# A change to a kernel

A Trainium2 kernel in Tile. Each change is traced through the code before it is run; then its result is given, and at the end why.

## The inputs

The reference program's inputs, by name, type and shape:

~~~text
x: float32 [2, 512, 1024]
ctx_4096: float32 [2, 1024, 1024]
g_xattn: float32 [1]
g_ffn: float32 [1]
L0_xattn_x1_scale: float32 [1]
L0_xattn_x1_zp: float32 [1]
L0_xattn_x2_scale: float32 [1]
L0_xattn_x2_zp: float32 [1]
L0_ffn_router_w: float32 [1024, 16]
L0_ffn_router_b: float32 [16]
L0_ffn_router_bias: float32 [16]
L0_ffn_ew1: float32 [16, 1024, 256]
L0_ffn_eb1: float32 [16, 256]
L0_ffn_ew2: float32 [16, 1024, 256]
L0_ffn_eb2: float32 [16, 256]
L0_ffn_ew3: float32 [16, 256, 1024]
L0_ffn_eb3: float32 [16, 1024]
L0_ffn_sw1: float32 [1024, 512]
L0_ffn_sb1: float32 [512]
L0_ffn_sw2: float32 [1024, 512]
L0_ffn_sb2: float32 [512]
L0_ffn_sw3: float32 [512, 1024]
L0_ffn_sb3: float32 [1024]
~~~

## The kernel

This version passes the check below.

~~~python
from contextlib import ExitStack
import concourse.bass as bass
import concourse.tile as tile
from concourse import mybir
from concourse.bass import ds, ts
from concourse.masks import make_identity
from concourse._compat import with_exitstack
F32 = mybir.dt.float32
F32R = mybir.dt.float32r
BF16 = mybir.dt.bfloat16
U8 = mybir.dt.uint8
I32 = mybir.dt.int32
AF = mybir.ActivationFunctionType
ALU = mybir.AluOpType
AX = mybir.AxisListType
P = 128
D = 1024
KD = D // P
B = 2
S = 512
TB = S // P
NT = B * TB
E = 16
G = 4
INTER = 256
EC = INTER // P
SC = 2 * INTER // P
EPS = 1e-5
LOWEST = -3.4028234663852886e38
@with_exitstack
def flamingo_block(
    ctx: ExitStack, tc: tile.TileContext,
    x, cx, scal, rw, rvec, hbias, ew1, ew2, ew3, eb3, sw1, sw2, sw3, sb3, out,
):
    nc = tc.nc
    xf = x.rearrange("b s d -> (b s) d")
    of = out.rearrange("b s d -> (b s) d")
    const = ctx.enter_context(tc.tile_pool(name="const", bufs=1))
    keep = ctx.enter_context(tc.tile_pool(name="keep", bufs=1))
    small = ctx.enter_context(tc.tile_pool(name="small", bufs=3))
    route = ctx.enter_context(tc.tile_pool(name="route", bufs=1))
    slabs = ctx.enter_context(tc.tile_pool(name="slabs", bufs=22))
    ps_mm = ctx.enter_context(tc.tile_pool(name="ps_mm", bufs=6, space=bass.MemoryType.PSUM))
    ps_tr = ctx.enter_context(tc.tile_pool(name="ps_tr", bufs=2, space=bass.MemoryType.PSUM))
    def slab(name, dtype, shape=(P, D)):
        return slabs.tile(list(shape), dtype, tag="slab", name=name)
    def bank(name, dtype=F32, shape=(P, 512)):
        return ps_mm.tile(list(shape), dtype, tag="mm", name=name)
    def tbank(name, dtype=F32, shape=(P, 512)):
        return ps_tr.tile(list(shape), dtype, tag="tr", name=name)
    sc_in = const.tile([P, 6], F32, name="sc_in")
    nc.sync.dma_start(sc_in, scal.partition_broadcast(P))
    X = [keep.tile([P, D], F32, name=f"X{t}") for t in range(NT)]
    def load_x(t, parts=1):
        for h in range(parts):
            cols = ts(h, D // parts)
            nc.sync.dma_start(X[t][:, cols], xf[ts(t, P), cols])
    def load_ctx(b, k):
        raw = slab(f"cr{b}_{k}", F32)
        nc.sync.dma_start(raw, cx[b, ts(k, P), :])
        return raw
    mhalf = const.tile([P, 1], F32, name="mhalf")
    nc.vector.memset(mhalf, -0.5)
    warm = const.tile([P, 1], F32, name="warm")
    nc.scalar.activation(warm, mhalf, AF.Silu)
    ident = const.tile([P, P], F32, name="ident")
    make_identity(nc, ident)
    ident_b = const.tile([P, P], BF16, name="ident_b")
    nc.scalar.copy(ident_b, ident)
    rs = const.tile([P, 4], F32, name="rs")
    nc.vector.reciprocal(rs, sc_in[:, 0:4])
    rs1, rs2 = rs[:, 0:1], rs[:, 2:3]
    nz = const.tile([P, 4], F32, name="nz")
    nc.vector.tensor_scalar(nz, sc_in[:, 0:4], -1.0, None, ALU.mult)
    z1c, z2c, nz1, nz2 = sc_in[:, 1:2], sc_in[:, 3:4], nz[:, 1:2], nz[:, 3:4]
    def row_norm(st, name):
        mv = small.tile([P, 2], F32, name=f"mv_{name}", tag="mv")
        nc.vector.bn_aggr(mv, st)
        ve = small.tile([P, 1], F32, name=f"ve_{name}", tag="ve")
        nc.gpsimd.tensor_scalar(ve, mv[:, 1:2], EPS, None, ALU.add)
        r = small.tile([P, 1], F32, name=f"r_{name}", tag="r")
        nc.gpsimd.tensor_tensor(r, ve, mhalf, ALU.pow)
        return mv[:, 0:1], r
    def row_stats(src, name):
        st = small.tile([P, 2, 6], F32, name=f"st_{name}", tag="st")
        for h in range(2):
            nc.vector.bn_stats(st[:, h, :], src[:, ts(h, 512)])
        return row_norm(st, name)
    def centre(eng, out, q8, nz):
        if eng == "act":
            nc.scalar.activation(out, q8, AF.Identity, bias=nz)
        elif eng == "dve":
            nc.vector.tensor_scalar(out, q8, nz, 1.0, ALU.add, ALU.mult)
        else:
            nc.gpsimd.tensor_scalar(out, q8, nz, 1.0, ALU.add, ALU.mult)
    xs_q, qs = {}, {}
    def qx_stats(t):
        m, r = row_stats(X[t], f"a{t}")
        a = small.tile([P, 1], F32, name=f"qa{t}", tag="qa")
        nc.gpsimd.tensor_mul(a, r, rs1)
        b = small.tile([P, 1], F32, name=f"qb{t}", tag="qb")
        nc.gpsimd.tensor_scalar(b, m, a, z1c, ALU.mult, ALU.subtract)
        xs_q[t] = a, b
    def qx_quant(t, eng8, eng):
        a, b = xs_q.pop(t)
        q8 = small.tile([P, D], U8, name=f"q8x{t}", tag="q8", bufs=4)
        if eng8 == "act":
            nb = small.tile([P, 1], F32, name=f"qn{t}", tag="qn")
            nc.gpsimd.tensor_scalar(nb, b, -1.0, None, ALU.mult)
            nc.scalar.activation(q8, X[t], AF.Identity, bias=nb, scale=a)
        else:
            nc.vector.tensor_scalar(q8, X[t], a, b, ALU.mult, ALU.subtract)
        qs[t] = small.tile([P, D], BF16, name=f"qx{t}", tag="w2k", bufs=3)
        centre(eng, qs[t], q8, nz1)
    def qx_turn(t, qT):
        q = qs.pop(t)
        pt = tbank(f"pq{t}", BF16, (P, KD, P))
        for k in range(KD):
            nc.tensor.transpose(pt[:, k, :], q[:, ts(k, P)], ident_b)
        nc.scalar.copy(qT, pt)
    def cx_quant(b, k, raw, cq, eng):
        q8 = small.tile([P, D], U8, name=f"q8c{b}_{k}", tag="q8", bufs=4)
        nc.vector.tensor_scalar(q8, raw, rs2, z2c, ALU.mult, ALU.add)
        centre(eng, cq, q8, nz2)
    def attn_acc(b, t):
        return [bank(f"at{b}_{t}_{h}") for h in range(2)]
    def attn_mm(acc, qT, cq, ks):
        for k in ks:
            for h in range(2):
                nc.tensor.matmul(acc[h], qT[:, k, :], cq[k][:, ts(h, 512)], start=(k == 0), stop=(k == KD - 1))
    xs_n, xns, pts = {}, {}, {}
    def ln_stats(i, acc):
        st = small.tile([P, 2, 6], F32, name=f"st_f{i}", tag="st")
        for h in range(2):
            xs = X[i][:, ts(h, 512)]
            nc.vector.scalar_tensor_tensor(xs, acc[h], cx_scale, xs, ALU.mult, ALU.add)
        for h in range(2):
            nc.vector.bn_stats(st[:, h, :], X[i][:, ts(h, 512)])
        m, r = row_norm(st, f"f{i}")
        nmr = small.tile([P, 1], F32, name=f"nmr{i}", tag="nmr")
        nc.gpsimd.tensor_scalar(nmr, m, r, -1.0, ALU.mult, ALU.mult)
        xs_n[i] = nmr, r
    def ln_norm(i):
        nmr, r = xs_n.pop(i)
        xns[i] = slab(f"xn{i}", F32)
        for h in range(2):
            nc.scalar.activation(xns[i][:, ts(h, 512)], X[i][:, ts(h, 512)], AF.Identity, bias=nmr, scale=r)
    def ln_turn(i):
        b, t = divmod(i, TB)
        for q in range(2):
            pt = tbank(f"px{i}_{q}", F32, (P, 4, P))
            for k in range(4):
                nc.tensor.transpose(pt[:, k, :], xns[i][:, ts(4 * q + k, P)], ident)
            nc.scalar.copy(XH[b][:, 4 * q : 4 * q + 4, ts(t, P)], pt)
            pts[i, q] = pt
    def ln_low(i):
        b, t = divmod(i, TB)
        for q in range(2):
            part = (slice(None), slice(4 * q, 4 * q + 4), ts(t, P))
            nc.vector.tensor_tensor(XL[b][part], pts.pop((i, q)), XH[b][part].bitcast(F32), ALU.subtract)
    def split_hi(name, raw):
        hi = slab(f"{name}h", F32R, raw.shape)
        nc.scalar.copy(hi, raw)
        return hi
    def split_lo(name, raw, hi, eng):
        lo = slab(f"{name}l", F32R, raw.shape)
        eng.tensor_tensor(lo, raw, hi.bitcast(F32), ALU.subtract)
        return lo
    def split(name, raw, eng):
        hi = split_hi(name, raw)
        return hi, split_lo(name, raw, hi, eng)
    def load_up(name, w1, w2, c):
        raws = []
        for n, w in (("a", w1), ("b", w2)):
            raw = slab(f"{name}{n}{c}r", F32, (P, KD, P))
            nc.sync.dma_start(raw, w(c))
            raws.append(raw)
        return raws
    def split_up(name, c, raws, eng):
        return [split(f"{name}{n}{c}", raw, eng) for n, raw in zip("ab", raws)]
    def up_mm(name, c, b, w, lo=0, n=S, i=(0, 1)):
        cols = slice(lo, lo + n)
        got = []
        for i in i:
            p = bank(f"{name}p{c}_{b}_{lo}_{i}")[:, :n]
            wh, wl = w[i]
            for wx, xx, first, last in ((wh, XH, True, False), (wh, XL, False, False), (wl, XH, False, True)):
                for k in range(KD):
                    nc.tensor.matmul(
                        p, wx[:, k, :], xx[b][:, k, cols], start=first and k == 0, stop=last and k == KD - 1
                    )
            got.append(p)
        return got
    def up_post(name, c, b, acc, b1, b2, hid, lo=0, n=S):
        hh, hl = hid
        out = slice(b * S + lo, b * S + lo + n)
        sa = small.tile([P, S], F32, name=f"{name}sa{c}_{b}_{lo}", tag="w2k", bufs=3)[:, :n]
        nc.scalar.activation(sa, acc[0], AF.Silu, bias=b1)
        nc.vector.scalar_tensor_tensor(sa, acc[1], b2, sa, ALU.add, ALU.mult)
        nc.scalar.copy(hh[:, out], sa)
        nc.vector.tensor_tensor(hl[:, out], sa, hh[:, out].bitcast(F32), ALU.subtract)
    def up(name, c, b, w, b1, b2, hid, lo=0, n=S):
        up_post(name, c, b, up_mm(name, c, b, w, lo, n), b1, b2, hid, lo, n)
    def load_down(name, w3, n):
        got = []
        for c in range(n):
            raw = slab(f"{name}d{c}r", F32)
            nc.sync.dma_start(raw, w3(c))
            got.append(split(f"{name}d{c}", raw, nc.vector))
        return got
    def down(name, t, hid, w3, scale):
        po = [bank(f"{name}po{t}_{h}") for h in range(2)]
        n = len(hid)
        for c, ((hh, hl), (wh, wl)) in enumerate(zip(hid, w3)):
            first, last = c == 0, c == n - 1
            for h in range(2):
                nc.tensor.matmul(po[h], hh[:, ts(t, P)], wh[:, ts(h, 512)], start=first, stop=False)
                nc.tensor.matmul(po[h], hh[:, ts(t, P)], wl[:, ts(h, 512)], start=False, stop=False)
            for h in range(2):
                nc.tensor.matmul(po[h], hl[:, ts(t, P)], wh[:, ts(h, 512)], start=False, stop=last)
        for h in range(2):
            xs = X[t][:, ts(h, 512)]
            nc.vector.scalar_tensor_tensor(xs, po[h], scale, xs, ALU.mult, ALU.add)
    def load_bias(name, row):
        bb = slab(f"{name}bias", F32)
        nc.sync.dma_start(bb, row)
        return bb
    def add_bias(t, bb, scale):
        nc.vector.scalar_tensor_tensor(X[t], bb, scale, X[t], ALU.mult, ALU.add)
    XH, XL = [None] * B, [None] * B
    sw1c = lambda c: sw1[:, ts(c, P)].rearrange("(k p) n -> p k n", p=P)
    sw2c = lambda c: sw2[:, ts(c, P)].rearrange("(k p) n -> p k n", p=P)
    lw = lambda c: load_up("s", sw1c, sw2c, c)
    hsh = []
    wsh = {}
    def new_hid(name):
        return (slab(f"{name}h", F32R), slab(f"{name}l", F32R))
    wr = {}
    NB = 2 * SC + 2 * E * EC
    br = const.tile([NB, P], F32, name="br")
    load_x(0, 2)
    load_x(1)
    raws = [load_ctx(0, k) for k in range(3)]
    load_x(2)
    raws += [load_ctx(0, k) for k in (3, 4)]
    load_x(3)
    raws += [load_ctx(0, k) for k in range(5, KD)]
    nc.sync.dma_start(br, hbias)
    wr[0] = lw(0)
    wr[1] = lw(1)
    load_x(4)
    load_x(5)
    tg = const.tile([P, 2], F32, name="tg")
    nc.scalar.activation(tg, sc_in[:, 4:6], AF.Tanh)
    cx_scale = const.tile([P, 1], F32, name="cx_scale")
    nc.vector.tensor_mul(cx_scale, sc_in[:, 0:1], sc_in[:, 2:3])
    nc.vector.tensor_mul(cx_scale, cx_scale, tg[:, 0:1])
    tgf = tg[:, 1:2]
    with tc.manual_schedule():
        qT = keep.tile([P, TB, KD, P], BF16, name="qT0", tag="xh1")
        cqa = keep.tile([P, KD, D], BF16, name="cq0", tag="xl1")
        cq = [cqa[:, k, :] for k in range(KD)]
        acc = {t: attn_acc(0, t) for t in range(2)}
        def cx0(k, eng):
            cx_quant(0, k, raws[k], cq[k], eng)
        def mm01(k):
            for t in range(2):
                attn_mm(acc[t], qT[:, t], cq, [k])
        qx_stats(0)
        qx_stats(1)
        qx_quant(0, "dve", "dve")
        qx_turn(0, qT[:, 0])
        qx_quant(1, "dve", "pool")
        cx0(0, "act")
        qx_turn(1, qT[:, 1])
        cx0(1, "pool")
        mm01(0)
        cx0(2, "pool")
        mm01(1)
        qx_stats(2)
        cx0(3, "act")
        mm01(2)
        qx_quant(2, "dve", "pool")
        mm01(3)
        cx0(4, "act")
        qx_stats(3)
        cx0(5, "act")
        mm01(4)
        mm01(5)
        cx0(6, "act")
        qx_turn(2, qT[:, 2])
        mm01(6)
        qx_quant(3, "dve", "pool")
        cx0(7, "dve")
        mm01(7)
        qx_turn(3, qT[:, 3])
        pbt = bank("pbt")[:, :NB]
        nc.tensor.transpose(pbt, br, ident[:NB, :NB])
        bT = const.tile([P, NB], F32, name="bT")
        nc.scalar.copy(bT, pbt)
        acc[2] = attn_acc(0, 2)
        attn_mm(acc[2], qT[:, 2], cq, range(KD))
        XH[0] = keep.tile([P, KD, S], F32R, name="XH0")
        XL[0] = keep.tile([P, KD, S], F32R, name="XL0")
        w0h = [split_hi(f"s{n}0", raw) for n, raw in zip("ab", wr[0])]
        ln_stats(0, acc[0])
        ln_norm(0)
        ln_stats(1, acc[1])
        ln_turn(0)
        acc[3] = attn_acc(0, 3)
        attn_mm(acc[3], qT[:, 3], cq, range(KD))
        ln_low(0)
        ln_norm(1)
        wsh[0] = [(hi, split_lo(f"s{n}0", raw, hi, nc.gpsimd)) for n, raw, hi in zip("ab", wr[0], w0h)]
        w1h = [split_hi(f"s{n}1", raw) for n, raw in zip("ab", wr[1])]
        ln_turn(1)
        ln_stats(2, acc[2])
        ln_low(1)
        ln_norm(2)
        w1a = w1h[0], split_lo("sa1", wr[1][0], w1h[0], nc.gpsimd)
        sb1c = lambda c: bT[:, c : c + 1]
        sb2c = lambda c: bT[:, SC + c : SC + c + 1]
        def sup(c, b, lo=0, n=S):
            up("s", c, b, wsh[c], sb1c(c), sb2c(c), hsh[c], lo, n)
        def sup_mm(c, b, lo, i=(0, 1)):
            return up_mm("s", c, b, wsh[c], lo, 256, i)
        def sup_post(c, b, lo, a):
            up_post("s", c, b, a, sb1c(c), sb2c(c), hsh[c], lo, 256)
        hsh.append(new_hid("sh0"))
        hsh.append(new_hid("sh1"))
        qT = keep.tile([P, TB, KD, P], BF16, name="qT1", tag="xh1")
        cqa = keep.tile([P, KD, D], BF16, name="cq1", tag="xl1")
        cq1 = [cqa[:, k, :] for k in range(KD)]
        raws = [load_ctx(1, k) for k in range(KD)]
        load_x(6)
        load_x(7)
        wr[2] = lw(2)
        def cx1(k, eng):
            cx_quant(1, k, raws[k], cq1[k], eng)
        a0 = sup_mm(0, 0, 0, (0,))
        ln_turn(2)
        a0 += sup_mm(0, 0, 0, (1,))
        ln_stats(3, acc[3])
        ln_low(2)
        ln_norm(3)
        wsh[1] = [w1a, (w1h[1], split_lo("sb1", wr[1][1], w1h[1], nc.gpsimd))]
        qx_stats(4)
        cx1(0, "pool")
        ln_turn(3)
        ln_low(3)
        sup_post(0, 0, 0, a0)
        a1 = sup_mm(1, 0, 0)
        qx_quant(4, "act", "pool")
        cx1(1, "act")
        cx1(2, "pool")
        qx_stats(5)
        qx_turn(4, qT[:, 0])
        sup_post(1, 0, 0, a1)
        a2 = sup_mm(0, 0, 256)
        qx_quant(5, "act", "pool")
        cx1(3, "act")
        cx1(4, "pool")
        qx_stats(6)
        cx1(5, "act")
        qx_turn(5, qT[:, 1])
        qx_quant(6, "act", "pool")
        qx_stats(7)
        sup_post(0, 0, 256, a2)
        a3 = sup_mm(1, 0, 256)
        cx1(6, "pool")
        cx1(7, "dve")
        sup_post(1, 0, 256, a3)
        w2h = [split_hi(f"s{n}2", raw) for n, raw in zip("ab", wr[2])]
        w2a = w2h[0], split_lo("sa2", wr[2][0], w2h[0], nc.gpsimd)
        qx_quant(7, "act", "pool")
        qx_turn(6, qT[:, 2])
        rwf = const.tile([P, KD, E], F32, name="rwf")
        nc.sync.dma_start(rwf, rw.rearrange("(k p) e -> p k e", p=P))
        rb2 = const.tile([2 * E, 1], F32, name="rb2")
        nc.gpsimd.memset(rb2, 0.0)
        nc.sync.dma_start(rb2[0:E], rvec[0:E].unsqueeze(1))
        rbi = const.tile([P, E], F32, name="rbi")
        nc.sync.dma_start(rbi, rvec[E : 2 * E].partition_broadcast(P))
        rws = slab("rws", F32R, (P, KD, P))
        nc.gpsimd.memset(rws.bitcast(F32), 0.0)
        nc.scalar.copy(rws[:, :, 0:E], rwf)
        nc.vector.tensor_tensor(rws[:, :, E : 2 * E], rwf, rws[:, :, 0:E].bitcast(F32), ALU.subtract)
        fold = const.tile([2 * E, E], F32, name="fold")
        nc.gpsimd.tensor_add(fold, ident[: 2 * E, :E], ident[: 2 * E, E : 2 * E])
        ones = const.tile([P, P], F32, name="ones")
        nc.gpsimd.memset(ones, 1.0)
        tie_i = const.tile([P, E], I32, name="tie_i")
        nc.gpsimd.iota(tie_i, pattern=[[-1, E]], base=E, channel_multiplier=0)
        tie = const.tile([P, E], F32, name="tie")
        nc.gpsimd.tensor_copy(tie, tie_i)
        lowest = const.tile([P, NT * E], F32, name="lowest")
        nc.gpsimd.memset(lowest, LOWEST)
        for t in (4, 5):
            acc[t] = attn_acc(1, t)
            attn_mm(acc[t], qT[:, t - TB], cq1, range(KD))
        qx_turn(7, qT[:, 3])
        wsh[2] = [w2a, (w2h[1], split_lo("sb2", wr[2][1], w2h[1], nc.gpsimd))]
        ln_stats(4, acc[4])
        ln_norm(4)
        acc[6] = attn_acc(1, 6)
        attn_mm(acc[6], qT[:, 2], cq1, range(KD))
        ln_stats(5, acc[5])
        acc[7] = attn_acc(1, 7)
        attn_mm(acc[7], qT[:, 3], cq1, range(KD))
        ln_stats(6, acc[6])
        XH[1] = keep.tile([P, KD, S], F32R, name="XH1", tag="xh1")
        XL[1] = keep.tile([P, KD, S], F32R, name="XL1", tag="xl1")
        hsh.append(new_hid("sh2"))
        ln_turn(4)
        ln_norm(5)
        ln_norm(6)
        ln_low(4)
        ln_stats(7, acc[7])
        a0 = sup_mm(2, 0, 0, (0,))
        ln_turn(5)
        ln_low(5)
        ln_norm(7)
        a0 += sup_mm(2, 0, 0, (1,))
        ln_turn(6)
        ln_low(6)
        sup_post(2, 0, 0, a0)
        a0 = sup_mm(2, 0, 256, (0,))
        ln_turn(7)
        ln_low(7)
        a0 += sup_mm(2, 0, 256, (1,))
        sup_post(2, 0, 256, a0)
    lT = slab("lT", F32)[: 2 * E]
    for b in range(B):
        pl = bank(f"pl{b}")
        for k in range(KD):
            nc.tensor.matmul(pl, rws[:, k, :], XH[b][:, k, :], start=(k == 0), stop=False)
            nc.tensor.matmul(pl, rws[:, k, :], XL[b][:, k, :], start=False, stop=(k == KD - 1))
        nc.scalar.activation(lT[:, ts(b, S)], pl[: 2 * E], AF.Identity, bias=rb2)
    sup(0, 1)
    plt = tbank("plt", F32, (P, NT, E))
    for t in range(NT):
        nc.tensor.matmul(plt[:, t, :], lT[:, ts(t, P)], fold, start=True, stop=True)
    sup(1, 1)
    def rt(name, shape=(P, NT, E), dtype=F32):
        return route.tile(list(shape), dtype, name=name, tag="big" if shape == (P, NT, E) else name, bufs=8 if shape == (P, NT, E) else 1)
    def over(v, n=E):
        return v.unsqueeze(2).to_broadcast([P, NT, n])
    mx = rt("mx", (P, NT))
    nc.vector.tensor_reduce(mx, plt, AX.X, ALU.max)
    ex = rt("ex")
    nc.vector.tensor_tensor(ex, plt, over(mx), ALU.subtract)
    nc.scalar.activation(ex, ex, AF.Exp)
    sm = rt("sm", (P, NT))
    nc.vector.tensor_reduce(sm, ex, AX.X, ALU.add)
    nc.vector.reciprocal(sm, sm)
    score = rt("score")
    nc.vector.tensor_mul(score, ex, over(sm))
    nc.vector.tensor_add(score, score, rbi.unsqueeze(1).to_broadcast([P, NT, E]))
    def first_max(name, v, n):
        m = rt(f"{name}m", (P, NT))
        nc.vector.tensor_reduce(m, v, AX.X, ALU.max)
        o = rt(f"{name}o", (P, NT, n))
        nc.vector.tensor_tensor(o, v, over(m, n), ALU.is_equal)
        order = tie[:, E - n :].unsqueeze(1).to_broadcast([P, NT, n])
        nc.vector.tensor_mul(o, o, order)
        nc.vector.tensor_reduce(m, o, AX.X, ALU.max)
        nc.vector.tensor_tensor(o, order, over(m, n), ALU.is_equal)
        return o
    low = lowest.rearrange("p (t e) -> p t e", e=E)
    gm = rt("gm", (P, NT, G))
    nc.vector.tensor_reduce(gm, score.rearrange("p t (g e) -> p t g e", g=G), AX.X, ALU.max)
    go = first_max("g1", gm, G)
    nc.vector.copy_predicated(gm, go.bitcast(I32), low[:, :, :G])
    go2 = first_max("g2", gm, G)
    nc.vector.tensor_add(go, go, go2)
    kept = rt("kept")
    nc.vector.tensor_copy(
        kept.rearrange("p t (g e) -> p t g e", g=G), go.unsqueeze(3).to_broadcast([P, NT, G, E // G])
    )
    masked = rt("masked")
    nc.vector.tensor_copy(masked, low)
    nc.vector.copy_predicated(masked, kept.bitcast(I32), score)
    sel = first_max("e1", masked, E)
    nc.vector.copy_predicated(masked, sel.bitcast(I32), low)
    sel2 = first_max("e2", masked, E)
    nc.vector.tensor_add(sel, sel, sel2)
    gate = rt("gate")
    nc.vector.tensor_mul(gate, score, sel)
    gs, hb = [], []
    eid = []
    def count_experts():
        pcn = tbank("pcn", F32, (P, NT, E))
        nc.tensor.matmul(pcn, ones, sel, start=True, stop=True)
        cnt = rt("cnt", (P, E))
        nc.vector.tensor_reduce(cnt, pcn.rearrange("p t e -> p e t"), AX.X, ALU.add)
        key = rt("key", (P, E))
        nc.vector.scalar_tensor_tensor(key, cnt, 0.0, tie, ALU.is_gt, ALU.mult)
        k8 = rt("k8", (P, 8))
        nc.vector.max(k8, key)
        idf = rt("idf", (P, 8))
        nc.vector.tensor_scalar(idf, k8, -1.0, float(E), ALU.mult, ALU.add)
        idi = rt("idi", (P, 8), I32)
        nc.vector.tensor_scalar(idi, idf, float(E - 1), None, ALU.min)
        for j in range(2):
            oh = rt(f"oh{j}", (P, E))
            nc.vector.tensor_scalar(oh, tie, k8[:, j : j + 1], None, ALU.is_equal)
            gj = rt(f"gj{j}")
            nc.vector.tensor_mul(gj, gate, oh.unsqueeze(1).to_broadcast([P, NT, E]))
            gv = rt(f"gv{j}", (P, NT))
            nc.vector.tensor_reduce(gv, gj, AX.X, ALU.add)
            nc.vector.tensor_scalar(gv, gv, tgf, None, ALU.mult)
            gs.append(gv)
            bs = rt(f"bs{j}", (P, 2, EC, E))
            nc.vector.tensor_mul(
                bs, bT[:, 2 * SC :].rearrange("p (w e c) -> p w c e", w=2, c=EC),
                oh.unsqueeze(1).unsqueeze(1).to_broadcast([P, 2, EC, E]),
            )
            bv = rt(f"bv{j}", (P, 2, EC))
            nc.vector.tensor_reduce(bv, bs, AX.X, ALU.add)
            hb.append(bv)
        eid.extend([nc.sync.value_load(idi[0:1, j : j + 1], min_val=0, max_val=E - 1) for j in range(2)])
    wsh[3] = split_up("s", 3, lw(3), nc.vector)
    hsh.append(new_hid("sh3"))
    sup(2, 1)
    count_experts()
    for b in range(B):
        sup(3, b)
    w3s = load_down("s", lambda c: sw3[ts(c, P), :], SC)
    bias_s = load_bias("s", sb3.partition_broadcast(P))
    for t in range(NT):
        add_bias(t, bias_s, tgf)
    def expert(j, e, bv, last):
        wc = lambda w: (lambda c: w[ds(e, 1), :, ts(c, P)].rearrange("o (k p) n -> p (o k) n", p=P))
        hid = []
        for c in range(EC):
            w = split_up(f"e{j}", c, load_up(f"e{j}", wc(ew1), wc(ew2), c), nc.vector)
            hid.append(new_hid(f"e{j}h{c}"))
            if c == EC - 1:
                bb = load_bias(f"e{j}", eb3[ds(e, 1), :].rearrange("o d -> (o d)").partition_broadcast(P))
                for t in range(NT):
                    add_bias(t, bb, gs[j][:, t : t + 1])
            for b in range(B):
                up(f"e{j}", c, b, w, bv[:, 0, c : c + 1], bv[:, 1, c : c + 1], hid[c])
        w3 = load_down(f"e{j}", lambda c: ew3[ds(e, 1), ts(c, P), :].rearrange("o p d -> (o p) d"), EC)
        for t in range(NT):
            down(f"e{j}", t, hid, w3, gs[j][:, t : t + 1])
            if last:
                for h in range(2):
                    nc.sync.dma_start(of[ts(t, P), ts(h, 512)], X[t][:, ts(h, 512)])
    for t in range(NT):
        down("s", t, hsh, w3s, tgf)
    for j in range(2):
        expert(j, eid[j], hb[j], j == 1)
_OUTS = [((2, 512, 1024), "float32")]
def _pack(i):
    import numpy as _np
    cat = lambda *names: _np.concatenate([_np.asarray(i[n]).reshape(-1) for n in names])
    return [
        i["x"],
        i["ctx_4096"],
        cat("L0_xattn_x1_scale", "L0_xattn_x1_zp", "L0_xattn_x2_scale", "L0_xattn_x2_zp", "g_xattn", "g_ffn"),
        i["L0_ffn_router_w"],
        cat("L0_ffn_router_b", "L0_ffn_router_bias"),
        cat("L0_ffn_sb1", "L0_ffn_sb2", "L0_ffn_eb1", "L0_ffn_eb2").reshape(-1, P),
        i["L0_ffn_ew1"],
        i["L0_ffn_ew2"],
        i["L0_ffn_ew3"],
        i["L0_ffn_eb3"],
        i["L0_ffn_sw1"],
        i["L0_ffn_sw2"],
        i["L0_ffn_sw3"],
        i["L0_ffn_sb3"],
    ]
def kernel(**inputs):
    import numpy as _np
    import concourse.bacc as _bacc
    import concourse.tile as _tile
    from concourse import mybir as _mybir
    from concourse.bass_utils import run_bass_kernel_spmd as _run
    nc = _bacc.Bacc("TRN2", target_bir_lowering=False, num_devices=1)
    arrays, args = {}, []
    for n, a in enumerate(_pack(inputs)):
        a = _np.ascontiguousarray(a)
        arrays[f"in_{n}_dram"] = a
        args.append(nc.dram_tensor(f"in_{n}_dram", a.shape, _mybir.dt.from_np(a.dtype), kind="ExternalInput").ap())
    for i, (shape, dtype) in enumerate(_OUTS):
        dt = _mybir.dt.from_np(_np.dtype(dtype))
        args.append(nc.dram_tensor(f"out_{i}_dram", shape, dt, kind="ExternalOutput").ap())
    with _tile.TileContext(nc) as tc:
        flamingo_block(tc, *args)
    r = _run(nc, [arrays], core_ids=[0])
    got = tuple(r.results[0][f"out_{i}_dram"] for i in range(len(_OUTS)))
    return got[0]
~~~

## The check

Each version is built for the chip and then run in the instruction-level simulator with its race detector on. The run must end, and the outputs must be finite and agree with the reference within bounds. A version can fail by a data race, a semaphore race, a deadlock, NaN or inf, wrong values, a read of memory that it has not written, or a refusal by the build. The simulator fills memory that was never written with NaN and refuses most reads of bytes that still belong to an earlier tile. Tile gives a tile its slot at its first write; tiles of one tag take their slots in the order in which the code first writes them, while other ready work may be reordered; a deadlock over slots is found when the kernel is built.

## Change 1, to the kernel above

~~~diff
--- before.py
+++ after.py
@@ -72,6 +72,10 @@
     rs1, rs2 = rs[:, 0:1], rs[:, 2:3]
     nz = const.tile([P, 4], F32, name="nz")
     nc.vector.tensor_scalar(nz, sc_in[:, 0:4], -1.0, None, ALU.mult)
+    z8 = const.tile([P, 4], U8, name="z8")
+    nc.vector.tensor_copy(z8, sc_in[:, 0:4])
+    zodd = const.tile([P, 4], F32, name="zodd")
+    nc.vector.tensor_tensor(zodd, z8, sc_in[:, 0:4], ALU.is_equal)
     z1c, z2c, nz1, nz2 = sc_in[:, 1:2], sc_in[:, 3:4], nz[:, 1:2], nz[:, 3:4]
     def row_norm(st, name):
         mv = small.tile([P, 2], F32, name=f"mv_{name}", tag="mv")
@@ -370,10 +374,10 @@
         cx1(6, "pool")
         cx1(7, "dve")
         sup_post(1, 0, 256, a3)
+        qx_quant(7, "dve", "pool")
+        qx_turn(6, qT[:, 2])
         w2h = [split_hi(f"s{n}2", raw) for n, raw in zip("ab", wr[2])]
         w2a = w2h[0], split_lo("sa2", wr[2][0], w2h[0], nc.gpsimd)
-        qx_quant(7, "act", "pool")
-        qx_turn(6, qT[:, 2])
         rwf = const.tile([P, KD, E], F32, name="rwf")
         nc.sync.dma_start(rwf, rw.rearrange("(k p) e -> p k e", p=P))
         rb2 = const.tile([2 * E, 1], F32, name="rb2")
@@ -429,33 +433,25 @@
         ln_low(7)
         a0 += sup_mm(2, 0, 256, (1,))
         sup_post(2, 0, 256, a0)
-    lT = slab("lT", F32)[: 2 * E]
-    for b in range(B):
-        pl = bank(f"pl{b}")
-        for k in range(KD):
-            nc.tensor.matmul(pl, rws[:, k, :], XH[b][:, k, :], start=(k == 0), stop=False)
-            nc.tensor.matmul(pl, rws[:, k, :], XL[b][:, k, :], start=False, stop=(k == KD - 1))
-        nc.scalar.activation(lT[:, ts(b, S)], pl[: 2 * E], AF.Identity, bias=rb2)
-    sup(0, 1)
-    plt = tbank("plt", F32, (P, NT, E))
-    for t in range(NT):
-        nc.tensor.matmul(plt[:, t, :], lT[:, ts(t, P)], fold, start=True, stop=True)
-    sup(1, 1)
     def rt(name, shape=(P, NT, E), dtype=F32):
-        return route.tile(list(shape), dtype, name=name, tag="big" if shape == (P, NT, E) else name, bufs=8 if shape == (P, NT, E) else 1)
+        full = shape == (P, NT, E)
+        return route.tile(list(shape), dtype, name=name, tag="full" if full else name, bufs=8 if full else 1)
     def over(v, n=E):
         return v.unsqueeze(2).to_broadcast([P, NT, n])
-    mx = rt("mx", (P, NT))
-    nc.vector.tensor_reduce(mx, plt, AX.X, ALU.max)
-    ex = rt("ex")
-    nc.vector.tensor_tensor(ex, plt, over(mx), ALU.subtract)
-    nc.scalar.activation(ex, ex, AF.Exp)
-    sm = rt("sm", (P, NT))
-    nc.vector.tensor_reduce(sm, ex, AX.X, ALU.add)
-    nc.vector.reciprocal(sm, sm)
-    score = rt("score")
-    nc.vector.tensor_mul(score, ex, over(sm))
-    nc.vector.tensor_add(score, score, rbi.unsqueeze(1).to_broadcast([P, NT, E]))
+    def router_logits():
+        lT = slab("lT", F32)[: 2 * E]
+        for b in range(B):
+            pl = bank(f"pl{b}")
+            for k in range(KD):
+                nc.tensor.matmul(pl, rws[:, k, :], XH[b][:, k, :], start=(k == 0), stop=False)
+                nc.tensor.matmul(pl, rws[:, k, :], XL[b][:, k, :], start=False, stop=(k == KD - 1))
+            nc.scalar.activation(lT[:, ts(b, S)], pl[: 2 * E], AF.Identity, bias=rb2)
+        return lT
+    def router_turn(lT):
+        plt = tbank("plt", F32, (P, NT, E))
+        for t in range(NT):
+            nc.tensor.matmul(plt[:, t, :], lT[:, ts(t, P)], fold, start=True, stop=True)
+        return plt
     def first_max(name, v, n):
         m = rt(f"{name}m", (P, NT))
         nc.vector.tensor_reduce(m, v, AX.X, ALU.max)
@@ -466,70 +462,73 @@
         nc.vector.tensor_reduce(m, o, AX.X, ALU.max)
         nc.vector.tensor_tensor(o, order, over(m, n), ALU.is_equal)
         return o
-    low = lowest.rearrange("p (t e) -> p t e", e=E)
-    gm = rt("gm", (P, NT, G))
-    nc.vector.tensor_reduce(gm, score.rearrange("p t (g e) -> p t g e", g=G), AX.X, ALU.max)
-    go = first_max("g1", gm, G)
-    nc.vector.copy_predicated(gm, go.bitcast(I32), low[:, :, :G])
-    go2 = first_max("g2", gm, G)
-    nc.vector.tensor_add(go, go, go2)
-    kept = rt("kept")
-    nc.vector.tensor_copy(
-        kept.rearrange("p t (g e) -> p t g e", g=G), go.unsqueeze(3).to_broadcast([P, NT, G, E // G])
-    )
-    masked = rt("masked")
-    nc.vector.tensor_copy(masked, low)
-    nc.vector.copy_predicated(masked, kept.bitcast(I32), score)
-    sel = first_max("e1", masked, E)
-    nc.vector.copy_predicated(masked, sel.bitcast(I32), low)
-    sel2 = first_max("e2", masked, E)
-    nc.vector.tensor_add(sel, sel, sel2)
-    gate = rt("gate")
-    nc.vector.tensor_mul(gate, score, sel)
-    gs, hb = [], []
-    eid = []
-    def count_experts():
+    key = route.tile([P, E], F32, name="key")
+    gate = route.tile([P, NT, E], F32, name="gate")
+    n_chosen = route.tile([P, 1], I32, name="n_chosen")
+    def choose(plt):
+        mx = rt("mx", (P, NT))
+        nc.vector.tensor_reduce(mx, plt, AX.X, ALU.max)
+        ex = rt("ex")
+        nc.vector.tensor_tensor(ex, plt, over(mx), ALU.subtract)
+        nc.scalar.activation(ex, ex, AF.Exp)
+        sm = rt("sm", (P, NT))
+        nc.vector.tensor_reduce(sm, ex, AX.X, ALU.add)
+        nc.vector.reciprocal(sm, sm)
+        score = rt("score")
+        nc.vector.tensor_mul(score, ex, over(sm))
+        nc.vector.tensor_add(score, score, rbi.unsqueeze(1).to_broadcast([P, NT, E]))
+        low = lowest.rearrange("p (t e) -> p t e", e=E)
+        gm = rt("gm", (P, NT, G))
+        nc.vector.tensor_reduce(gm, score.rearrange("p t (g e) -> p t g e", g=G), AX.X, ALU.max)
+        go = first_max("g1", gm, G)
+        nc.vector.copy_predicated(gm, go.bitcast(I32), low[:, :, :G])
+        go2 = first_max("g2", gm, G)
+        nc.vector.tensor_add(go, go, go2)
+        kept = rt("kept")
+        nc.vector.tensor_copy(
+            kept.rearrange("p t (g e) -> p t g e", g=G), go.unsqueeze(3).to_broadcast([P, NT, G, E // G])
+        )
+        masked = rt("masked")
+        nc.vector.tensor_copy(masked, low)
+        nc.vector.copy_predicated(masked, kept.bitcast(I32), score)
+        sel = first_max("e1", masked, E)
+        nc.vector.copy_predicated(masked, sel.bitcast(I32), low)
+        sel2 = first_max("e2", masked, E)
+        nc.vector.tensor_add(sel, sel, sel2)
+        nc.vector.tensor_mul(gate, score, sel)
+        return sel
+    def count(sel):
         pcn = tbank("pcn", F32, (P, NT, E))
         nc.tensor.matmul(pcn, ones, sel, start=True, stop=True)
         cnt = rt("cnt", (P, E))
         nc.vector.tensor_reduce(cnt, pcn.rearrange("p t e -> p e t"), AX.X, ALU.add)
-        key = rt("key", (P, E))
-        nc.vector.scalar_tensor_tensor(key, cnt, 0.0, tie, ALU.is_gt, ALU.mult)
-        k8 = rt("k8", (P, 8))
-        nc.vector.max(k8, key)
-        idf = rt("idf", (P, 8))
-        nc.vector.tensor_scalar(idf, k8, -1.0, float(E), ALU.mult, ALU.add)
-        idi = rt("idi", (P, 8), I32)
-        nc.vector.tensor_scalar(idi, idf, float(E - 1), None, ALU.min)
-        for j in range(2):
-            oh = rt(f"oh{j}", (P, E))
-            nc.vector.tensor_scalar(oh, tie, k8[:, j : j + 1], None, ALU.is_equal)
-            gj = rt(f"gj{j}")
-            nc.vector.tensor_mul(gj, gate, oh.unsqueeze(1).to_broadcast([P, NT, E]))
-            gv = rt(f"gv{j}", (P, NT))
-            nc.vector.tensor_reduce(gv, gj, AX.X, ALU.add)
-            nc.vector.tensor_scalar(gv, gv, tgf, None, ALU.mult)
-            gs.append(gv)
-            bs = rt(f"bs{j}", (P, 2, EC, E))
-            nc.vector.tensor_mul(
-                bs, bT[:, 2 * SC :].rearrange("p (w e c) -> p w c e", w=2, c=EC),
-                oh.unsqueeze(1).unsqueeze(1).to_broadcast([P, 2, EC, E]),
-            )
-            bv = rt(f"bv{j}", (P, 2, EC))
-            nc.vector.tensor_reduce(bv, bs, AX.X, ALU.add)
-            hb.append(bv)
-        eid.extend([nc.sync.value_load(idi[0:1, j : j + 1], min_val=0, max_val=E - 1) for j in range(2)])
-    wsh[3] = split_up("s", 3, lw(3), nc.vector)
-    hsh.append(new_hid("sh3"))
-    sup(2, 1)
-    count_experts()
-    for b in range(B):
-        sup(3, b)
-    w3s = load_down("s", lambda c: sw3[ts(c, P), :], SC)
-    bias_s = load_bias("s", sb3.partition_broadcast(P))
-    for t in range(NT):
-        add_bias(t, bias_s, tgf)
-    def expert(j, e, bv, last):
+        nc.vector.tensor_scalar(cnt, cnt, 0.0, None, ALU.is_gt)
+        nc.vector.tensor_mul(key, cnt, tie)
+        n = rt("n", (P, 1))
+        nc.vector.tensor_reduce(n, cnt, AX.X, ALU.add)
+        nc.vector.tensor_copy(n_chosen, n)
+    def next_expert(j):
+        m = rt(f"m{j}", (P, 1))
+        nc.vector.tensor_reduce(m, key, AX.X, ALU.max)
+        ei = rt(f"ei{j}", (P, 1), I32)
+        nc.vector.tensor_scalar(ei, m, -1.0, float(E), ALU.mult, ALU.add)
+        oh = rt(f"oh{j}", (P, E))
+        nc.vector.tensor_scalar(oh, tie, m, None, ALU.is_equal)
+        nc.vector.scalar_tensor_tensor(key, key, m, key, ALU.is_lt, ALU.mult)
+        gj = rt(f"gj{j}")
+        nc.vector.tensor_mul(gj, gate, oh.unsqueeze(1).to_broadcast([P, NT, E]))
+        gv = rt(f"gv{j}", (P, NT))
+        nc.vector.tensor_reduce(gv, gj, AX.X, ALU.add)
+        nc.vector.tensor_scalar(gv, gv, tgf, None, ALU.mult)
+        bs = rt(f"bs{j}", (P, 2, EC, E))
+        nc.vector.tensor_mul(
+            bs, bT[:, 2 * SC :].rearrange("p (w e c) -> p w c e", w=2, c=EC),
+            oh.unsqueeze(1).unsqueeze(1).to_broadcast([P, 2, EC, E]),
+        )
+        bv = rt(f"bv{j}", (P, 2, EC))
+        nc.vector.tensor_reduce(bv, bs, AX.X, ALU.add)
+        return nc.sync.value_load(ei[0:1, 0:1], min_val=0, max_val=E - 1), gv, bv
+    def expert(j, e, gv, bv, store):
         wc = lambda w: (lambda c: w[ds(e, 1), :, ts(c, P)].rearrange("o (k p) n -> p (o k) n", p=P))
         hid = []
         for c in range(EC):
@@ -538,19 +537,90 @@
             if c == EC - 1:
                 bb = load_bias(f"e{j}", eb3[ds(e, 1), :].rearrange("o d -> (o d)").partition_broadcast(P))
                 for t in range(NT):
-                    add_bias(t, bb, gs[j][:, t : t + 1])
+                    add_bias(t, bb, gv[:, t : t + 1])
             for b in range(B):
                 up(f"e{j}", c, b, w, bv[:, 0, c : c + 1], bv[:, 1, c : c + 1], hid[c])
         w3 = load_down(f"e{j}", lambda c: ew3[ds(e, 1), ts(c, P), :].rearrange("o p d -> (o p) d"), EC)
         for t in range(NT):
-            down(f"e{j}", t, hid, w3, gs[j][:, t : t + 1])
-            if last:
-                for h in range(2):
-                    nc.sync.dma_start(of[ts(t, P), ts(h, 512)], X[t][:, ts(h, 512)])
-    for t in range(NT):
-        down("s", t, hsh, w3s, tgf)
+            down(f"e{j}", t, hid, w3, gv[:, t : t + 1])
+            if store:
+                store_x(t)
+    def store_x(t):
+        for h in range(2):
+            nc.sync.dma_start(of[ts(t, P), ts(h, 512)], X[t][:, ts(h, 512)])
+    def shared_down(hid):
+        w3 = load_down("s", lambda c: sw3[ts(c, P), :], SC)
+        bb = load_bias("s", sb3.partition_broadcast(P))
+        for t in range(NT):
+            add_bias(t, bb, tgf)
+        for t in range(NT):
+            down("s", t, hid, w3, tgf)
+    lT = router_logits()
+    sup(0, 1)
+    plt = router_turn(lT)
+    sup(1, 1)
+    sel = choose(plt)
+    wsh[3] = split_up("s", 3, lw(3), nc.vector)
+    hsh.append(new_hid("sh3"))
+    sup(2, 1)
+    count(sel)
+    chosen = [next_expert(j) for j in range(2)]
+    for b in range(B):
+        sup(3, b)
+    shared_down(hsh)
     for j in range(2):
-        expert(j, eid[j], hb[j], j == 1)
+        expert(j, *chosen[j], j == 1)
+    def attention_exact(b):
+        cqs = []
+        for k in range(KD):
+            c = load_ctx(b, k)
+            q8 = small.tile([P, D], U8, name=f"q8g{b}_{k}", tag="q8", bufs=4)
+            nc.vector.tensor_scalar(q8, c, rs2, z2c, ALU.mult, ALU.add)
+            nc.vector.tensor_scalar(c, q8, z2c, None, ALU.subtract)
+            cqs.append(c)
+        for t in range(TB):
+            i = b * TB + t
+            load_x(i)
+            qx_stats(i)
+            a, nb = xs_q.pop(i)
+            q8 = small.tile([P, D], U8, name=f"q8y{i}", tag="q8", bufs=4)
+            nc.vector.tensor_scalar(q8, X[i], a, nb, ALU.mult, ALU.subtract)
+            q = slab(f"qy{i}", F32)
+            nc.vector.tensor_scalar(q, q8, z1c, None, ALU.subtract)
+            qT = slab(f"qyT{i}", F32, (P, KD, P))
+            for h in range(2):
+                pt = tbank(f"pqy{i}_{h}", F32, (P, 4, P))
+                for k in range(4):
+                    nc.tensor.transpose(pt[:, k, :], q[:, ts(4 * h + k, P)], ident)
+                nc.scalar.copy(qT[:, 4 * h : 4 * h + 4, :], pt)
+            acc = attn_acc(b, t)
+            attn_mm(acc, qT, cqs, range(KD))
+            ln_stats(i, acc)
+            ln_norm(i)
+            ln_turn(i)
+            ln_low(i)
+    zi = rt("zi", (P, 1), I32)
+    nc.vector.tensor_tensor(zi, zodd[:, 1:2], zodd[:, 3:4], ALU.mult)
+    z_fit = nc.values_load(zi[0:1, 0:1], min_val=0, max_val=1)
+    with tc.If(z_fit < 1):
+        for b in range(B):
+            attention_exact(b)
+        count(choose(router_turn(router_logits())))
+        hid = []
+        for c in range(SC):
+            wsh[c] = split_up("s", c, lw(c), nc.vector)
+            hid.append(new_hid(f"sh{c}"))
+            for b in range(B):
+                up("s", c, b, wsh[c], sb1c(c), sb2c(c), hid[c])
+        shared_down(hid)
+        for j in range(2):
+            expert(j, *next_expert(j), j == 1)
+    n_exp = nc.values_load(n_chosen[0:1, 0:1], min_val=2, max_val=E)
+    with tc.If(n_exp > 2):
+        with tc.For_i(2, n_exp):
+            expert(2, *next_expert(2), False)
+        for t in range(NT):
+            store_x(t)
 _OUTS = [((2, 512, 1024), "float32")]
 def _pack(i):
     import numpy as _np
~~~

### Trace

1. The hunks, in order.
- Hunk 1 adds `z8` (U8, [128,4]) and `zodd` (F32, [128,4]) in `const`, both from `sc_in[:, 0:4]` on VectorE.
- Hunk 2 moves `qx_quant(7, ...)` and `qx_turn(6, ...)` ahead of `w2h`/`w2a`, and moves tile 7's quantisation from "act" to "dve". Tags touched: `q8`, `qn`, `w2k`, `tr`, `slab`.
- Hunk 3 wraps the router in `router_logits` and `router_turn`. The `route` tag "big" becomes "full", still 8 slots.
- Hunk 4 makes `key`, `gate`, `n_chosen` lasting tiles, adds `choose`, `count`, `next_expert`, and passes `gv` into `expert`.
- Hunk 5 adds `store_x`, `shared_down`, the main call order, `attention_exact`, `tc.If(z_fit < 1)`, and `tc.If(n_exp > 2)` around `tc.For_i(2, n_exp)`.

2. Hunk 1. `sc_in` is written by the first DMA. `tensor_tensor(zodd, z8, sc_in[:, 0:4], ALU.is_equal)` has two SBUF inputs, both from partition 0, so the different-quadrant hang cannot arise. Column 1 is x1_zp and column 3 is x2_zp. `zi = zodd[:,1] * zodd[:,3]` is 1 when both zero points are whole numbers in 0..255, otherwise 0. That lies inside `min_val=0, max_val=1`.

3. Hunk 2. `qx_quant(7)` pops `xs_q[7]`, which `qx_stats(7)` set earlier. `qx_turn(6)` pops `qs[6]`, set by `qx_quant(6, "act", "pool")`. The "dve" form computes X·a − b. The "act" form computed X·a + nb with nb = −b, which is the same value up to rounding.
Do the 3 `w2k` slots still suffice? At this point `qx6`, the `sa` tile of `sup_post(1, 0, 256, a3)` and `qx7` are held. That `sa` has all its readers written earlier, so `qx7` has a slot: 3 of 3. The order inside the tag is unchanged. Only the slab splits move later, and their first reader is `sup_mm(2, ...)` further down.

4. Main order. Old: logits, `sup(0,1)`, `plt`, `sup(1,1)`, scoring, `wsh[3]`, `sup(2,1)`, count, `sup(3,b)`, `load_down`, bias, down, experts. The new lines give exactly this sequence, so the slab and `mm` peaks outside the branches do not move.
Tag "full": `ex`, `score`, `kept`, `masked`, `e1o`, `e2o`, `gj0`, `gj1` make 8 tiles in 8 slots. `gate` now has its own 512-byte tile; `gj1` no longer needs a released slot.

5. `count` and `next_expert`, with numbers. `tie[e] = 16 − e`. `cnt` becomes 0/1 and `key = cnt·tie`. With experts 3 and 9 chosen, key[3] = 13 and key[9] = 7.
Trip j=0: m = 13, `ei` = −13 + 16 = 3, and `oh` marks e=3. `scalar_tensor_tensor(key, key, m, key, ALU.is_lt, ALU.mult)` keeps only entries below 13, so key[3] becomes 0.
Trip j=1: m = 7, `ei` = 9. These equal the old `k8[:,0]` and `k8[:,1]`.
The clamp `min(E − 1)` is gone. Can `ei` reach 16? Only with m = 0. Each token's `sel + sel2` marks two different experts, because the first is masked to `low` before "e2". So n ≥ 2, both calls see m ≥ 1, and `min_val=2` holds for `n_exp`.
`ei` is I32 written from fp32 on VectorE, in SBUF. All inputs of the three-operand op start at partition 0. `key` is first written in `count(sel)` and `gate` in `choose`, both before `next_expert` reads them.

6. Which branches run? The input values are not printed. The passing code centres `q8` into BF16 and handles exactly two experts. That fits integral zero points and n = 2, so both branches are probably skipped at run time. Both are still built, so slot demand inside them counts.

7. Slabs in `attention_exact`. Live from outside: `rws` (read by `router_logits` in the branch), 1 slot. `hsh` and the old `wsh` have no reader after the main path, since the branch overwrites `wsh[c]` and uses the new `hid`.
For b=0: 8 context slabs, each rewritten in place after `q8` reads it. Per tile, `qy`, `qyT` and `xn` add 3, freed after the transposes, `attn_mm` and `ln_turn`. Even with batch 1's 8 loads early, the total is 1 + 16 + 3 = 20 of 22.
`tr` (2 banks): `pqy` h=0 and h=1 are freed by the scalar copies. `px` q=0 and q=1 are held until `ln_low` of the same tile, and the next tile's `pqy` comes after that in the code. No cycle forms. `mm`: 2 of 6.
Operands: `attn_mm(acc, qT, cqs, ...)` is F32 × F32, [128,128] by [128,512], one bank each, with `start=(k == 0)`. The transposes take F32 with `ident`. `load_x(i)` rewrites `X[i]` after the main stores read it; Tile tracks that dependency.

8. Shared and expert work in the first branch. At c=3: `rws` 1, `hid` 8, raws 2, splits 4, total 15. `shared_down`: `rws` 1, `hid` 8, `w3` 8, a raw and the bias give 19, within 22. Experts need 4 hid + 6 + bias, then 4 down splits. The tags `m0`, `ei0`, `gv0`, `bv0`, `mx`, `cnt`, `n` have one slot each. Their first tiles' last readers precede the `If`, so the second tiles get the slot. Tag "full" takes 8 new tiles after the earlier 8 are done.
`XH`/`XL` are rewritten by `ln_turn`/`ln_low` before `router_logits` reads them. `count` rewrites `key` and `n_chosen` before the later `values_load`.

9. Second branch. `n_chosen` is written on the main path, so the load is defined even when the first branch is skipped. Trip 2 takes the third-largest key; the last trip, n_exp − 1, takes the smallest nonzero key, so m ≥ 1 throughout and `ei` ≤ 15. `store=False` in the loop, then all 8 tiles are stored again after the loop. Tiles made in the body are read only in the body. If both branches are skipped, the output is the main path's store at j=1, covering 8 × 128 rows and both halves.

10. SBUF growth. New lasting tiles: `gate` 512 bytes, a third `bs` 256 bytes, `oh2` 64, and about ten small tiles; `k8`, `idf`, `idi` leave. This is about 1 KiB per partition. The exact total depends on padding; it is not summed.

11. Weighing. No certain fault was found. Outside hunk 2, the main path reproduces the old values and call order. The branches stay within slabs (20 of 22), `tr` (2 of 2) and "full" (8 of 8). The open risks lie in the builder: repeated tile names inside `If`, a `value_load` within a dynamic loop, and a thin SBUF margin. The first two are not decided by the printed lines. The riskiest new access is the unclamped `ei` feeding `ds(e, 1)` into `ew1`. It is closed by `copy_predicated(masked, sel.bitcast(I32), low)`, which forces two distinct experts. The forecast is a pass.

Verdict before the run: it passes the check (chance of passing: 62 in 100).

### Result

The version passed the check.

## Why change 1 passed

A near version read memory that it had not written, or went out of bounds:

~~~text
RuntimeError: Attempt to read data for sbuf tensor ni_3567 (id: 507) accessed memory that's potentially conflicting with
  - ni_1501 (line 438, id: 252)
~~~

From that version to this one:

~~~diff
--- before.py
+++ after.py
@@ -465,4 +465,5 @@
     key = route.tile([P, E], F32, name="key")
     gate = route.tile([P, NT, E], F32, name="gate")
+    n_chosen = route.tile([P, 1], I32, name="n_chosen")
     def choose(plt):
         mx = rt("mx", (P, NT))
@@ -506,7 +507,5 @@
         n = rt("n", (P, 1))
         nc.vector.tensor_reduce(n, cnt, AX.X, ALU.add)
-        ni = rt("ni", (P, 1), I32)
-        nc.vector.tensor_copy(ni, n)
-        return ni
+        nc.vector.tensor_copy(n_chosen, n)
     def next_expert(j):
         m = rt(f"m{j}", (P, 1))
@@ -565,5 +564,5 @@
     hsh.append(new_hid("sh3"))
     sup(2, 1)
-    n_chosen = count(sel)
+    count(sel)
     chosen = [next_expert(j) for j in range(2)]
     for b in range(B):
@@ -607,5 +606,5 @@
         for b in range(B):
             attention_exact(b)
-        n_chosen = count(choose(router_turn(router_logits())))
+        count(choose(router_turn(router_logits())))
         hid = []
         for c in range(SC):
~~~

The weakest place was `nc.values_load(n_chosen[0:1, 0:1], min_val=2, max_val=E)`, which follows `tc.If(z_fit < 1)` and runs whether or not that branch is taken. `count` is traced twice, once on the main path and once inside the branch.

In the near version each call made `ni = rt("ni", (P, 1), I32)`, two tiles sharing the one slot of tag "ni". The line `n_chosen = count(choose(router_turn(router_logits())))` rebound the Python name at build time, so the load named the branch's tile. The message fits this: the read is of `ni_3567`, and the bytes belong to `ni_1501`, likely the main-path tile. The branch was therefore likely skipped and its tile never written.

The deciding rule comes from the message and the check: most reads must name the tile that wrote the bytes, and such a read of bytes of an earlier tile in the same slot is refused.

The passing version makes `n_chosen = route.tile([P, 1], I32, name="n_chosen")` once. Both calls write it through `nc.vector.tensor_copy(n_chosen, n)`, so `count(sel)` defines it on every path. `key` and `gate` are made once in the same way, which covers `next_expert(2)`. The first branch body was likely not run, and no run shows whether the loop ran. The pass settles nothing about the chip.

The trace in hindsight. Step 9 decided it: "`n_chosen` is written on the main path, so the load is defined even when the first branch is skipped." Step 11 ranked the unclamped `ei` as riskiest; the near run points to the `n_chosen` load.

Step 3 is false in "their first reader is `sup_mm(2, ...)`": `w2h[0]` is first read by `split_lo("sa2", ...)` and `w2h[1]` by `split_lo("sb2", ...)`.

Step 4's "the slab and `mm` peaks outside the branches do not move" does not follow from the call order alone: `rws` is now read again by `router_logits` inside the branch, so it holds one slab slot through the rest of the main path, where the old code could release it after the router.

Step 6 guessed from unprinted inputs; the near message likely confirms the skip of the first branch only. Step 10 left SBUF unsummed. The pass settles that SBUF fits and that the build accepts repeated names inside `If` and `value_load` in the loop. Values from the branch bodies remain unshown.

To carry over. When a helper that creates a tile is called both before and inside a `tc.If`, check which tile each Python name holds after the block, since the last traced call wins even if the branch is skipped. A value read after the branch must sit in one tile that is written on the path that skips it.
